# A change to a kernel

A Trainium2 kernel in raw Bass. Each change is traced through the code before it is run; then its result is given, and at the end why.

## The inputs

From the reference program:

~~~python
kernel_name = 'mk_adj_preln_d2_adj_r2_c246d4'
~~~

The reference program's inputs, by name, type and shape:

~~~text
x: float32 [32, 256, 512]
adj: float32 [256, 256]
L0_gnn_W_lang: float32 [512, 512]
L0_gnn_W_grav: float32 [512, 512]
L0_gnn_W_V: float32 [512, 512]
L0_gnn_W_O: float32 [512, 512]
L0_gnn_gate_logit: float32 []
L0_gnn_log_sigma: float32 []
L1_gnn_bias: float32 [512]
~~~

## The kernel

This version passes the check below.

~~~python
from contextlib import ExitStack
import concourse.bass as bass
from concourse import mybir
F32 = mybir.dt.float32
F32R = mybir.dt.float32r
ALU = mybir.AluOpType
ACT = mybir.ActivationFunctionType
P = 128
LN_EPS = 1e-5
EPS = 1e-8
def adjacency_block(nc, x, adj, w_lang_t, w_grav_t, w_v, w_o_t, gate_logit, log_sigma, bias, out):
    B, N, D = x.shape
    DC = D // P
    NC = N // P
    GP = 2
    C = GP * NC
    PAIRS = B // GP
    assert (D, N) == (512, 256) and PAIRS % 2 == 0 and PAIRS >= 4 and DC == C == 4
    x_pairs = x.rearrange("(p g) (k r) d -> p r (g k) d", g=GP, r=P)
    out_pairs = out.rearrange("(p g) (k r) d -> p r (g k) d", g=GP, r=P)
    with ExitStack() as ctx:
        def sb(name, shape, dt=F32):
            return ctx.enter_context(nc.sbuf_tensor(name, shape, dt))
        def hi_lo(name, shape):
            return [sb(name + "_hi", shape, F32R), sb(name + "_lo", shape, F32R)]
        def sem(name):
            return ctx.enter_context(nc.semaphore(name))
        ring = [ctx.enter_context(nc.psum_tensor(f"ring{j}", [P, 512], F32)) for j in range(3)]
        rows = ctx.enter_context(nc.psum_tensor("rows", [P, GP, N], F32))
        gram_l = [ctx.enter_context(nc.psum_tensor(f"gram_l{b}", [P, NC, N], F32)) for b in range(GP)]
        gram_g = [ctx.enter_context(nc.psum_tensor(f"gram_g{b}", [P, NC, N], F32)) for b in range(GP)]
        k_turned = gram_l
        PLACES = [(name, j) for name in ("zl_lo", "zg_lo", "x1_ready", "v_lo") for j in range(4)]
        TURNS_AND_OUTPUTS = [("hT_lo", 0), ("hT_lo", 1), ("out_ready", 0), ("hT_lo", 2), ("out_ready", 1), ("hT_lo", 3),
                             ("out_ready", 2), ("out_ready", 3)]
        PLACES += TURNS_AND_OUTPUTS
        assert len(PLACES) % 3 == 0
        def place_of(name, j):
            return PLACES.index((name, j))
        ident = sb("ident", [P, P])
        ones = sb("ones", [P, P])
        ones_r = sb("ones_r", [P, P], F32R)
        neg_half = sb("neg_half", [P, C])
        adj_raw = sb("adj_raw", [P, NC, N])
        mask = sb("mask", [P, NC, N])
        adj2 = hi_lo("adj2", [P, NC, N])
        bias_b = sb("bias_b", [P, D])
        scal = sb("scal", [P, 12])
        GATE, LSIG, E_GATE, SIGMA, DEN, W_L, W_G, TWO_S2, INV, NEG_INV = range(10)
        w_lang = hi_lo("w_lang", [P, DC, D])
        w_grav = hi_lo("w_grav", [P, DC, D])
        w_vo = hi_lo("w_vo", [P, DC, D])
        x_in = [sb(f"x_in{i}", [P, C, D]) for i in range(2)]
        x1 = sb("x1", [P, C, D])
        h = sb("h", [P, C, D])
        hT = hi_lo("hT", [P, DC, C * P])
        zl_parts = sb("zl_parts", [P, 2, DC, C * P], F32R)
        zg_parts = sb("zg_parts", [P, 2, DC, C * P], F32R)
        zl = [zl_parts[:, 1], zl_parts[:, 0]]
        zg = [zg_parts[:, 1], zg_parts[:, 0]]
        v = hi_lo("v", [P, C, D])
        kernels = sb("kernels", [P, 2 * GP, NC * N])
        kl = [kernels[:, b].rearrange("p (k n) -> p k n", k=NC) for b in range(GP)]
        kg = [kernels[:, GP + b].rearrange("p (k n) -> p k n", k=NC) for b in range(GP)]
        blocks_l = sb("blocks_l", [P, GP, 2, P])
        blocks_g = sb("blocks_g", [P, GP, 2, P])
        kT = [hi_lo(f"kT{b}", [P, NC, N]) for b in range(GP)]
        h1s = hi_lo("h1s", [P, C, D])
        sq_b = sb("sq_b", [P, GP, N])
        diag = hi_lo("diag", [P, C, P])
        unused = sb("unused", [P, 2, C, P], mybir.dt.bfloat16)
        def col(name, n=C, dt=F32):
            return sb("c_" + name, [P, n], dt)
        st0, st1 = sb("st0", [P, C, 6]), sb("st1", [P, C, 6])
        mv0, mv1 = sb("mv0", [P, C, 2]), sb("mv1", [P, C, 2])
        ve0, rs0, nm0 = col("ve0"), col("rs0"), col("nm0")
        ve1, rs1, nm1 = col("ve1"), col("rs1"), col("nm1")
        nrm2, nrm2c, rn, sq = col("nrm2"), col("nrm2c"), col("rn"), col("sq")
        rn_s = [col("rn_hi", dt=F32R), col("rn_lo", dt=F32R)]
        sq_s = [col("sq_hi", dt=F32R), col("sq_lo", dt=F32R)]
        sum_l, sum_g = col("sum_l"), col("sum_g")
        deg_l, degc_l, inv_l, fac_l = col("deg_l"), col("degc_l"), col("inv_l"), col("fac_l")
        degc_g, inv_g, fac_g = col("degc_g"), col("inv_g"), col("fac_g")
        raw_lang = kernels
        raw_v = x_in[1]
        raw_grav = raw_o = x1
        wv_s, wo_s = v, h1s
        names = """wait_carrier ld_x_0 ld_x_1 ld_x_2 ld_x_3 x_moved ld_adj ld_small ld_lang_0 ld_lang_1 ld_lang_2 ld_lang_3 ld_grav ld_wv ld_wo st_out_0 st_out_1 st_out_2 st_out_3
            c_ident c_ones c_mask c_adj2 c_exp c_col c_lang_hi c_lang_lo c_grav_hi c_grav_lo
            c_wv_hi c_wv_lo c_wo_hi c_wo_lo mm_wvo c_vo_hi c_vo_lo
            stat0 var0 rstd0 norm0 h_ready mm_t hT_hi hT_lo
            mm_zl zl_hi zl_lo mm_zg zg_hi zg_lo mm_v v_hi v_lo
            mm_gl blocks_l_out mm_fix_l fixed_l dg_l nrm_c rn_ready rn_split diag_l mm_bcl kl_mask kl_sum
            mm_gg blocks_g_out mm_fix_g fixed_g dg_g sq_split diag_g mm_bcg sqb y_lin y_dist kg_exp kg_sum
            col_l col_g kg_scaled k_ready mm_kt kT_hi kT_lo
            mm_o x1_ready stat1 var1 rstd1 norm1 h1_f h1_hi h1_lo x1_bias mm_l out_ready""".split()
        S = {n: sem(n) for n in names}
        def after(eng, name, per, p, n):
            value = per * p + n
            if isinstance(value, int) and value <= 0:
                return
            eng.wait_ge(S[name], value)
        def standing_alone(eng):
            eng.sem_inc(S["wait_carrier"], 1)
        f = lambda t: t.bitcast(F32)
        def pairs(eng, one_pair):
            one_pair(0, 0, first=True)
            with eng.Fori(0, (PAIRS - 2) // 2) as turn:
                one_pair(2 * turn + 1, 1)
                one_pair(2 * turn + 2, 0)
            one_pair(PAIRS - 1, 1, last=True)
        def ring_bank(name, j):
            return ring[place_of(name, j) % 3]
        block = ctx.enter_context(nc.Block())
        @block.sync
        def _(sp):
            def load(p, par, c):
                sp.dma_start(x_in[par][:, c, :], x_pairs[p][:, c, :]).then_inc(S[f"ld_x_{c}"], 16)
            for c in range(C):
                load(0, 0, c)
            by_rows = lambda w: w.rearrange("(c r) e -> r c e", r=P)
            for j in range(DC):
                e = slice(j * P, (j + 1) * P)
                sp.dma_start(raw_lang[:, :, e], by_rows(w_lang_t)[:, :, e]).then_inc(S[f"ld_lang_{j}"], 16)
            sp.dma_start(raw_grav[:], by_rows(w_grav_t)).then_inc(S["ld_grav"], 16)
            sp.dma_start(raw_v[:], by_rows(w_v)).then_inc(S["ld_wv"], 16)
            sp.dma_start(adj_raw[:], by_rows(adj)).then_inc(S["ld_adj"], 16)
            sp.wait_ge(S["c_grav_lo"], 1)
            sp.dma_start(raw_o[:], by_rows(w_o_t)).then_inc(S["ld_wo"], 16)
            sp.wait_ge(S["c_wv_lo"], 1)
            for c in range(C):
                load(1, 1, c)
            def store(q, c):
                after(sp, "out_ready", C, q + 1, c + 1)
                sp.dma_start(out_pairs[q][:, c, :], x1[:, c, :]).then_inc(S[f"st_out_{c}"], 16)
            def one_pair(p, par, first=False, last=False):
                if not first:
                    for c in range(C):
                        if not last:
                            after(sp, "x_moved", C, p - 1, c + 1)
                            load(p + 1, 1 - par, c)
                    for c in range(C):
                        store(p - 1, c)
            pairs(sp, one_pair)
            for c in range(C):
                store(PAIRS - 1, c)
            for c in range(C):
                sp.wait_ge(S[f"st_out_{c}"], 16 + 16 * PAIRS)
        @block.tensor
        def _(pe):
            def product(dst, lhs, rhs, terms, then=None):
                todo = [(lhs(a, t), rhs(b, t)) for t in range(terms) for a, b in ((0, 0), (0, 1), (1, 0))]
                for n, (l, r) in enumerate(todo):
                    mm = pe.matmul(dst, l, r, start=(n == 0), stop=(n == len(todo) - 1))
                if then is not None:
                    mm.then_inc(S[then], 1)
            def bank(reader, j, p, prior=None):
                place = place_of(reader, j)
                name, j = PLACES[(place - 3) % len(PLACES)]
                ahead = {"hT_lo": 1, "x1_ready": -1}.get(name, 0)
                if prior is not None:
                    after(pe, *prior)
                else:
                    after(pe, name, 4, p + ahead - (place < 3), j + 1)
                return ring[place % 3]
            def turn_h_chunk(p, j, prior=None):
                if j == 0:
                    after(pe, "h_ready", C, p + 1, C)
                dst = bank("hT_lo", j, p, prior)
                for c in range(C):
                    mm = pe.transpose(dst[:, c * P:(c + 1) * P], h[:, c, j * P:(j + 1) * P], ident[:])
                mm.then_inc(S["mm_t"], 1)
            def project_z(p, reader, w, done, split=None):
                for j in range(DC):
                    dst = bank(reader, j, p)
                    if split is not None:
                        pe.wait_ge(S[split], j + 1)
                    product(dst[:], lambda a, t: w[a][:, t, j * P:(j + 1) * P], lambda b, t: hT[b][:, t, :], DC, done)
            def project_v(p, js, first):
                for j in js:
                    dst = bank("v_lo", j, p, ("c_vo_lo", 0, 0, DC) if first and j < 3 else None)
                    product(dst[:], lambda a, t: hT[a][:, t, j * P:(j + 1) * P], lambda b, t: w_vo[b][:, t, :], DC, "mm_v")
            def gram(dst, z, parts, b, done):
                c = NC * b
                product(dst[b][:, 0, :], lambda a, t: z[a][:, t, c * P:(c + 1) * P],
                        lambda a, t: z[a][:, t, b * N:(b + 1) * N], DC)
                for t in range(DC):
                    mm = pe.matmul(dst[b][:, 1, :], z[0][:, t, (c + 1) * P:(c + 2) * P],
                                   parts[:, :, t, (c + 1) * P:(c + 2) * P], start=(t == 0), stop=(t == DC - 1))
                mm.then_inc(S[done], 1)
            def mirror(p, dst, blocks, copied, done):
                for b in range(GP):
                    after(pe, copied, GP, p, b + 1)
                    pe.matmul(dst[b][:, 1, P:2 * P], blocks[:, b, 1, :], ident[:], is_transpose=True,
                              start=False, stop=True, skip_group_check=True)
                    pe.transpose(dst[b][:, 1, 0:P], blocks[:, b, 0, :], ident[:]).then_inc(S[done], 1)
            def spread(done):
                for a in range(2):
                    mm = pe.matmul(rows[:].rearrange("p a n -> p (a n)"), ones_r[:], diag[a][:].rearrange("p c r -> p (c r)"),
                                   start=(a == 0), stop=(a == 1))
                mm.then_inc(S[done], 1)
            def turn_k(q, bs=range(GP)):
                for b in bs:
                    after(pe, "k_ready", GP, q, b + 1)
                    for m in range(NC):
                        for k in range(NC):
                            mm = pe.transpose(k_turned[b][:, m, k * P:(k + 1) * P], kl[b][:, k, m * P:(m + 1) * P], ident[:])
                    mm.then_inc(S["mm_kt"], 1)
            def attend(p, prior=None, js=range(C)):
                for j in js:
                    b, k = divmod(j, NC)
                    dst = bank("x1_ready", j, p, prior if j < 3 else None)
                    after(pe, "kT_lo", GP, p - 1, b + 1)
                    product(dst[:], lambda a, t: kT[b][a][:, t, k * P:(k + 1) * P], lambda a, t: v[a][:, NC * b + t, :], NC, "mm_o")
            def convolve_chunk(p, j, prior=None):
                b, m = divmod(j, NC)
                dst = bank("out_ready", j, p, prior)
                after(pe, "h1_lo", C, p - 1, NC * (b + 1))
                product(dst[:], lambda a, t: adj2[a][:, t, m * P:(m + 1) * P], lambda a, t: h1s[a][:, NC * b + t, :], NC, "mm_l")
            def one_pair(p, par, first=False, last=False):
                after(pe, "hT_lo", DC, p, DC)
                if first:
                    project_z(p, "zl_lo", w_lang, "mm_zl", "c_lang_lo")
                    pe.wait_ge(S["c_grav_lo"], 1)
                    project_z(p, "zg_lo", w_grav, "mm_zg")
                    pe.wait_ge(S["c_wv_lo"], 1)
                    pe.wait_ge(S["c_wo_lo"], 1)
                    for j in range(DC):
                        dst = bank("x1_ready", j, p, ("c_vo_lo", 0, 0, 1) if j == 3 else None)
                        product(dst[:], lambda a, t: wv_s[a][:, t, j * P:(j + 1) * P], lambda b, t: wo_s[b][:, t, :], DC, "mm_wvo")
                else:
                    project_z(p, "zl_lo", w_lang, "mm_zl")
                    turn_k(p - 1)
                    project_z(p, "zg_lo", w_grav, "mm_zg")
                    attend(p)
                after(pe, "zl_lo", DC, p, DC)
                for b in range(GP):
                    gram(gram_l, zl, zl_parts, b, "mm_gl")
                after(pe, "zg_lo", DC, p, DC)
                for b in range(GP):
                    after(pe, "y_lin", GP, p - 1, b + 1)
                    gram(gram_g, zg, zg_parts, b, "mm_gg")
                mirror(p, gram_l, blocks_l, "blocks_l_out", "mm_fix_l")
                project_v(p, (0,), first)
                mirror(p, gram_g, blocks_g, "blocks_g_out", "mm_fix_g")
                project_v(p, (1,), first)
                after(pe, "diag_l", 2, p, 2)
                spread("mm_bcl")
                project_v(p, (2,), first)
                after(pe, "kl_sum", C, p, C)
                after(pe, "diag_g", 2, p, 2)
                spread("mm_bcg")
                project_v(p, (3,), first)
                for name, j in TURNS_AND_OUTPUTS:
                    if name == "hT_lo" and not last:
                        turn_h_chunk(p, j, ("v_lo", C, p, C) if first and j == 3 else None)
                    if name == "out_ready" and not first:
                        convolve_chunk(p, j, ("v_lo", C, p, C) if last and j in (1, 2) else None)
            pe.wait_ge(S["c_ident"], 2)
            for j in range(C):
                turn_h_chunk(-1, j)
            pe.wait_ge(S["c_ones"], 3)
            pairs(pe, one_pair)
            for b in range(GP):
                turn_k(PAIRS - 1, (b,))
                attend(PAIRS, ("out_ready", C, PAIRS - 1, C), (NC * b, NC * b + 1))
            for j in range(C):
                convolve_chunk(PAIRS, j, None if j == 3 else ("x1_ready", C, PAIRS - 1, 2 if j == 0 else C))
        @block.scalar
        def _(act):
            def round_hi(dst, src, done):
                act.activation(dst, src, ACT.Copy).then_inc(S[done], 1)
            def split_hi(p, made, place, dst, done, js=range(4)):
                for j in js:
                    after(act, made, 4, p, j + 1)
                    round_hi(dst[0][:, j, :], ring_bank(place, j)[:], done)
            def normalise_h(p, par):
                after(act, "norm0", 1, p, 1)
                after(act, "mm_t", DC, p - 1, DC)
                if not (isinstance(p, int) and p < 2):
                    after(act, "h1_lo", C, p - 2, C)
                for c in range(C):
                    act.activation(h[:, c, :], x_in[par][:, c, :], ACT.Relu, bias=nm0[:, c:c + 1],
                                   scale=rs0[:, c:c + 1]).then_inc(S["h_ready"], 1)
            def normalise_h1(q, cs=range(C), half=0):
                after(act, "norm1", 1, q, half + 1)
                for c in cs:
                    act.activation(h1s[0][:, c, :], x1[:, c, :], ACT.Relu, bias=nm1[:, c:c + 1],
                                   scale=rs1[:, c:c + 1]).then_inc(S["h1_hi"], 1)
            def copy_blocks(p, g, blocks, made, done):
                for b in range(GP):
                    after(act, made, GP, p, b + 1)
                    act.activation(blocks[:, b].rearrange("p a n -> p (a n)"),
                                   g[b][:].rearrange("p k n -> p (k n)")[:, P:3 * P], ACT.Copy).then_inc(S[done], 1)
            def copy_sq_rows(p):
                after(act, "mm_bcg", 1, p, 1)
                act.activation(sq_b[:], rows[:], ACT.Copy).then_inc(S["sqb"], 1)
            def gauss(q, b):
                after(act, "y_dist", C, q, NC * (b + 1))
                act.activation(kg[b][:], kg[b][:], ACT.Exp, scale=scal[:, NEG_INV:NEG_INV + 1]).then_inc(S["kg_exp"], 1)
            def scale_g(q, b):
                after(act, "col_g", 3 * GP, q, 3 * (b + 1))
                for k in range(NC):
                    c = NC * b + k
                    act.activation(kg[b][:, k, :], kg[b][:, k, :], ACT.Copy, scale=fac_g[:, c:c + 1]).then_inc(S["kg_scaled"], 1)
            def kernel_hi(q, bs=range(GP)):
                for b in bs:
                    after(act, "mm_kt", GP, q, b + 1)
                    round_hi(kT[b][0][:], k_turned[b][:], "kT_hi")
            normalise_h(0, 0)
            split_hi(0, "mm_t", "hT_lo", hT, "hT_hi")
            act.wait_ge(S["ld_small"], 48)
            act.activation(scal[:, E_GATE:E_GATE + 1], scal[:, GATE:GATE + 1], ACT.Exp, scale=-1.0).then_inc(S["c_exp"], 1)
            act.activation(scal[:, SIGMA:SIGMA + 1], scal[:, LSIG:LSIG + 1], ACT.Exp).then_inc(S["c_exp"], 1)
            act.wait_ge(S["ld_grav"], 16)
            round_hi(w_grav[0][:], raw_grav[:], "c_grav_hi")
            def one_pair(p, par, first=False, last=False):
                q = p - 1
                if first:
                    split_hi(p, "mm_zl", "zl_lo", zl, "zl_hi", (0, 1))
                    act.wait_ge(S["ld_wv"], 16)
                    round_hi(wv_s[0][:], raw_v[:], "c_wv_hi")
                    split_hi(p, "mm_zl", "zl_lo", zl, "zl_hi", (2, 3))
                    act.wait_ge(S["ld_wo"], 16)
                    round_hi(wo_s[0][:], raw_o[:], "c_wo_hi")
                    split_hi(p, "mm_zg", "zg_lo", zg, "zg_hi")
                    split_hi(0, "mm_wvo", "x1_ready", w_vo, "c_vo_hi")
                    copy_blocks(p, gram_l, blocks_l, "mm_gl", "blocks_l_out")
                    copy_blocks(p, gram_g, blocks_g, "mm_gg", "blocks_g_out")
                else:
                    gauss(q, 0)
                    gauss(q, 1)
                    split_hi(p, "mm_zl", "zl_lo", zl, "zl_hi", (0,))
                    scale_g(q, 0)
                    split_hi(p, "mm_zl", "zl_lo", zl, "zl_hi", (1,))
                    scale_g(q, 1)
                    split_hi(p, "mm_zl", "zl_lo", zl, "zl_hi", (2, 3))
                    kernel_hi(q)
                    split_hi(p, "mm_zg", "zg_lo", zg, "zg_hi")
                    copy_blocks(p, gram_l, blocks_l, "mm_gl", "blocks_l_out")
                    normalise_h1(q)
                    copy_blocks(p, gram_g, blocks_g, "mm_gg", "blocks_g_out")
                split_hi(p, "mm_v", "v_lo", v, "v_hi", (0, 1))
                if not last:
                    normalise_h(p + 1, 1 - par)
                split_hi(p, "mm_v", "v_lo", v, "v_hi", (2,))
                copy_sq_rows(p)
                split_hi(p, "mm_v", "v_lo", v, "v_hi", (3,))
                if not last:
                    split_hi(p + 1, "mm_t", "hT_lo", hT, "hT_hi")
            pairs(act, one_pair)
            last_pair = PAIRS - 1
            gauss(last_pair, 0)
            gauss(last_pair, 1)
            scale_g(last_pair, 0)
            kernel_hi(last_pair, (0,))
            scale_g(last_pair, 1)
            kernel_hi(last_pair, (1,))
            for b in range(GP):
                normalise_h1(last_pair, (NC * b, NC * b + 1), half=b)
        @block.vector
        def _(dve):
            def rest_lo(dst, src, hi, done):
                dve.tensor_tensor(dst, src, f(hi), ALU.subtract).then_inc(S[done], 1)
            def split_lo(p, made, place, dst, done, js=range(4)):
                for j in js:
                    after(dve, made, 4, p, j + 1)
                    rest_lo(dst[1][:, j, :], ring_bank(place, j)[:], dst[0][:, j, :], done)
            def statistics(src, st, made, cs):
                for c in cs:
                    dve.bn_stats(st[:, c, :], src[:, c, :]).then_inc(S[made], 1)
            def load_statistics(p, par, cs):
                for c in cs:
                    after(dve, f"ld_x_{c}", 16, p, 16)
                    statistics(x_in[par], st0, "stat0", (c,))
            def mean_variance(p, st, mv, made, var, cs=range(C)):
                after(dve, made, C, p, cs[-1] + 1)
                standing_alone(dve)
                for c in cs:
                    dve.bn_aggr(mv[:, c, :], st[:, c, :]).then_inc(S[var], 1)
            def shift(p, mv, rs, nm, rstd, norm, cs=range(C), half=0):
                after(dve, rstd, 2, p, 2 * half + 2)
                at = slice(cs[0], cs[-1] + 1)
                dve.scalar_tensor_tensor(out=nm[:, at], in0=mv[:, at, 0], scalar=-1.0, in1=rs[:, at],
                                         op0=ALU.mult, op1=ALU.mult).then_inc(S[norm], 1)
            def complete(p, g, blocks, made, done):
                for b in range(GP):
                    after(dve, made, GP, p, b + 1)
                    block_11 = g[b][:, 1, P:2 * P]
                    dve.tensor_tensor(block_11, block_11, blocks[:, b, 1, :], ALU.add).then_inc(S[done], 1)
            def diagonals(p, kind, g, dst, made, done):
                for b in range(GP):
                    after(dve, made, GP, p, b + 1)
                    for k in range(NC):
                        c = NC * b + k
                        dve.tensor_tensor_reduce(unused[:, kind, c, :], g[b][:, k, k * P:(k + 1) * P], ident[:], 1.0, 0.0,
                                                 ALU.mult, ALU.add, dst[:, c:c + 1]).then_inc(S[done], 1)
            def mask_cosine(p, b):
                dve.scalar_tensor_tensor(out=kl[b][:], in0=gram_l[b][:], scalar=0.0, in1=mask[:],
                                         op0=ALU.max, op1=ALU.mult).then_inc(S["kl_mask"], 1)
            def sum_cosine(p):
                after(dve, "mm_bcl", 1, p, 1)
                for c in range(C):
                    b, k = divmod(c, NC)
                    after(dve, "kl_mask", GP, p, b + 1)
                    dve.tensor_tensor_reduce(kl[b][:, k, :], kl[b][:, k, :], rows[:, b, :], 1.0, 0.0,
                                             ALU.mult, ALU.add, sum_l[:, c:c + 1]).then_inc(S["kl_sum"], 1)
            def factor_l(p):
                n = 4
                after(dve, "kl_sum", C, p, C)
                dve.tensor_tensor(deg_l[:], rn[:], sum_l[:], ALU.mult).then_inc(S["col_l"], 1)
                after(dve, "col_l", n, p, 1)
                dve.tensor_scalar(degc_l[:], deg_l[:], EPS, None, ALU.max).then_inc(S["col_l"], 1)
                after(dve, "col_l", n, p, 2)
                dve.reciprocal(inv_l[:], degc_l[:]).then_inc(S["col_l"], 1)
                after(dve, "col_l", n, p, 3)
                dve.scalar_tensor_tensor(out=fac_l[:], in0=inv_l[:], scalar=scal[:, W_L:W_L + 1], in1=rn[:],
                                         op0=ALU.mult, op1=ALU.mult).then_inc(S["col_l"], 1)
            def distance(q, b):
                after(dve, "sqb", 1, q, 1)
                for k in range(NC):
                    ins = dve.scalar_tensor_tensor(out=kg[b][:, k, :], in0=gram_g[b][:, k, :], scalar=-2.0, in1=sq_b[:, b, :],
                                                   op0=ALU.mult, op1=ALU.add)
                ins.then_inc(S["y_lin"], 1)
                after(dve, "y_lin", GP, q, b + 1)
                for k in range(NC):
                    c = NC * b + k
                    dve.tensor_scalar(kg[b][:, k, :], kg[b][:, k, :], sq[:, c:c + 1], 0.0, ALU.add, ALU.max).then_inc(S["y_dist"], 1)
            def sum_gauss(q, b):
                after(dve, "kg_exp", GP, q, b + 1)
                cs = slice(NC * b, NC * b + NC)
                for k in range(NC):
                    c = NC * b + k
                    dve.tensor_tensor_reduce(kg[b][:, k, :], kg[b][:, k, :], mask[:, k, :], 1.0, 0.0,
                                             ALU.mult, ALU.add, sum_g[:, c:c + 1]).then_inc(S["kg_sum"], 1)
                n = 3 * GP
                after(dve, "kg_sum", C, q, NC * (b + 1))
                dve.tensor_scalar(degc_g[:, cs], sum_g[:, cs], EPS, None, ALU.max).then_inc(S["col_g"], 1)
                after(dve, "col_g", n, q, 3 * b + 1)
                dve.reciprocal(inv_g[:, cs], degc_g[:, cs]).then_inc(S["col_g"], 1)
                after(dve, "col_g", n, q, 3 * b + 2)
                dve.tensor_scalar(fac_g[:, cs], inv_g[:, cs], scal[:, W_G:W_G + 1], None, ALU.mult).then_inc(S["col_g"], 1)
            def mix(q, b):
                after(dve, "col_l", 4, q, 4)
                for k in range(NC):
                    c = NC * b + k
                    after(dve, "kg_scaled", C, q, c + 1)
                    ins = dve.scalar_tensor_tensor(out=kl[b][:, k, :], in0=kl[b][:, k, :], scalar=fac_l[:, c:c + 1],
                                                   in1=kg[b][:, k, :], op0=ALU.mult, op1=ALU.add)
                ins.then_inc(S["k_ready"], 1)
            def kernel_lo(q, bs=range(GP)):
                for b in bs:
                    after(dve, "kT_hi", GP, q, b + 1)
                    rest_lo(kT[b][1][:], k_turned[b][:], kT[b][0][:], "kT_lo")
            def residual(q, cs=range(C)):
                for c in cs:
                    after(dve, "mm_o", C, q, c + 1)
                    after(dve, "x_moved", C, q, c + 1)
                    dve.tensor_tensor(x1[:, c, :], x1[:, c, :], ring_bank("x1_ready", c)[:], ALU.add).then_inc(S["x1_ready"], 1)
                    after(dve, "x1_ready", C, q, c + 1)
                    statistics(x1, st1, "stat1", (c,))
            def affine_h1(q, cs=range(C), half=0):
                after(dve, "norm1", 1, q, half + 1)
                for c in cs:
                    dve.tensor_scalar(h[:, c, :], x1[:, c, :], rs1[:, c:c + 1], nm1[:, c:c + 1],
                                      ALU.mult, ALU.add).then_inc(S["h1_f"], 1)
            def split_h1(q, cs=range(C)):
                for c in cs:
                    after(dve, "h1_f", C, q, c + 1)
                    after(dve, "h1_hi", C, q, c + 1)
                    dve.scalar_tensor_tensor(out=h1s[1][:, c, :], in0=h[:, c, :], scalar=0.0, in1=f(h1s[0][:, c, :]),
                                             op0=ALU.max, op1=ALU.subtract).then_inc(S["h1_lo"], 1)
            def finish(q, cs=range(C)):
                for c in cs:
                    after(dve, "x1_bias", C, q, c + 1)
                    after(dve, "mm_l", C, q, c + 1)
                    dve.tensor_tensor(x1[:, c, :], x1[:, c, :], ring_bank("out_ready", c)[:], ALU.add).then_inc(S["out_ready"], 1)
            dve.sem_inc(S["out_ready"], C)
            for c in range(C):
                dve.sem_inc(S[f"st_out_{c}"], 16)
            dve.memset(ones[:], 1.0).then_inc(S["c_ones"], 1)
            dve.memset(neg_half[:], -0.5).then_inc(S["c_ones"], 1)
            dve.wait_ge(S["c_ones"], 1)
            dve.tensor_copy(ones_r[:], ones[:]).then_inc(S["c_ones"], 1)
            for c in range(C):
                dve.wait_ge(S[f"ld_x_{c}"], 16)
                statistics(x_in[0], st0, "stat0", (c,))
            mean_variance(0, st0, mv0, "stat0", "var0")
            shift(0, mv0, rs0, nm0, "rstd0", "norm0")
            for j in range(DC):
                e = slice(j * P, (j + 1) * P)
                dve.wait_ge(S[f"ld_lang_{j}"], 16)
                dve.tensor_copy(w_lang[0][:, :, e], raw_lang[:, :, e]).then_inc(S["c_lang_hi"], 1)
                dve.wait_ge(S["c_lang_hi"], j + 1)
                rest_lo(w_lang[1][:, :, e], raw_lang[:, :, e], w_lang[0][:, :, e], "c_lang_lo")
            split_lo(0, "hT_hi", "hT_lo", hT, "hT_lo")
            dve.wait_ge(S["c_grav_hi"], 1)
            rest_lo(w_grav[1][:], raw_grav[:], w_grav[0][:], "c_grav_lo")
            dve.wait_ge(S["ld_adj"], 16)
            squares = blocks_g[:].rearrange("p b a n -> p b (a n)")
            dve.tensor_tensor(squares, adj_raw[:], adj_raw[:], ALU.mult).then_inc(S["c_adj2"], 1)
            dve.wait_ge(S["c_adj2"], 1)
            dve.tensor_copy(adj2[0][:], squares).then_inc(S["c_adj2"], 1)
            dve.wait_ge(S["c_adj2"], 2)
            rest_lo(adj2[1][:], squares, adj2[0][:], "c_adj2")
            s = lambda i: scal[:, i:i + 1]
            dve.wait_ge(S["c_exp"], 2)
            steps = [
                lambda: dve.tensor_scalar(s(DEN), s(E_GATE), 1.0, None, ALU.add),
                lambda: dve.reciprocal(s(W_L), s(DEN)),
                lambda: dve.tensor_scalar(s(W_G), s(W_L), -1.0, 1.0, ALU.mult, ALU.add),
                lambda: dve.scalar_tensor_tensor(out=s(TWO_S2), in0=s(SIGMA), scalar=2.0, in1=s(SIGMA), op0=ALU.mult, op1=ALU.mult),
                lambda: dve.reciprocal(s(INV), s(TWO_S2)),
                lambda: dve.tensor_scalar(s(NEG_INV), s(INV), -1.0, None, ALU.mult),
            ]
            for n, step in enumerate(steps):
                step().then_inc(S["c_col"], 1)
                dve.wait_ge(S["c_col"], n + 1)
            def one_pair(p, par, first=False, last=False):
                q = p - 1
                if first:
                    split_lo(p, "zl_hi", "zl_lo", zl, "zl_lo", (0, 1))
                    dve.wait_ge(S["c_wv_hi"], 1)
                    rest_lo(wv_s[1][:], raw_v[:], wv_s[0][:], "c_wv_lo")
                    split_lo(p, "zl_hi", "zl_lo", zl, "zl_lo", (2, 3))
                    dve.wait_ge(S["c_wo_hi"], 1)
                    rest_lo(wo_s[1][:], raw_o[:], wo_s[0][:], "c_wo_lo")
                    split_lo(p, "zg_hi", "zg_lo", zg, "zg_lo")
                    split_lo(0, "c_vo_hi", "x1_ready", w_vo, "c_vo_lo")
                    load_statistics(1, 1, range(C))
                    mean_variance(1, st0, mv0, "stat0", "var0")
                    shift(1, mv0, rs0, nm0, "rstd0", "norm0")
                    dve.wait_ge(S["c_mask"], 2)
                else:
                    distance(q, 0)
                    distance(q, 1)
                    split_lo(p, "zl_hi", "zl_lo", zl, "zl_lo", (0,))
                    sum_gauss(q, 0)
                    sum_gauss(q, 1)
                    split_lo(p, "zl_hi", "zl_lo", zl, "zl_lo", (1,))
                    mix(q, 0)
                    mix(q, 1)
                    split_lo(p, "zl_hi", "zl_lo", zl, "zl_lo", (2, 3))
                    kernel_lo(q)
                    split_lo(p, "zg_hi", "zg_lo", zg, "zg_lo", (0, 1))
                    if not last:
                        load_statistics(p + 1, 1 - par, (0, 1))
                    split_lo(p, "zg_hi", "zg_lo", zg, "zg_lo", (2,))
                    if not last:
                        load_statistics(p + 1, 1 - par, (2, 3))
                        mean_variance(p + 1, st0, mv0, "stat0", "var0")
                    split_lo(p, "zg_hi", "zg_lo", zg, "zg_lo", (3,))
                    if not last:
                        shift(p + 1, mv0, rs0, nm0, "rstd0", "norm0")
                    residual(q)
                    mean_variance(q, st1, mv1, "stat1", "var1")
                    shift(q, mv1, rs1, nm1, "rstd1", "norm1")
                    affine_h1(q)
                    split_h1(q, (0,))
                complete(p, gram_l, blocks_l, "mm_fix_l", "fixed_l")
                diagonals(p, 0, gram_l, nrm2, "fixed_l", "dg_l")
                if not first:
                    split_h1(q, (1,))
                for b in range(GP):
                    mask_cosine(p, b)
                complete(p, gram_g, blocks_g, "mm_fix_g", "fixed_g")
                diagonals(p, 1, gram_g, sq, "fixed_g", "dg_g")
                if not first:
                    split_h1(q, (2, 3))
                split_lo(p, "v_hi", "v_lo", v, "v_lo", (0,))
                sum_cosine(p)
                split_lo(p, "v_hi", "v_lo", v, "v_lo", (1,))
                factor_l(p)
                split_lo(p, "v_hi", "v_lo", v, "v_lo", (2,))
                if last:
                    distance(p, 0)
                    distance(p, 1)
                split_lo(p, "v_hi", "v_lo", v, "v_lo", (3,))
                if last:
                    sum_gauss(p, 0)
                    mix(p, 0)
                    finish(q, (0, 1))
                    sum_gauss(p, 1)
                    finish(q, (2,))
                    mix(p, 1)
                    finish(q, (3,))
                else:
                    for name, j in TURNS_AND_OUTPUTS:
                        if name == "hT_lo":
                            split_lo(p + 1, "hT_hi", "hT_lo", hT, "hT_lo", (j,))
                        elif not first:
                            finish(q, (j,))
            pairs(dve, one_pair)
            last_pair = PAIRS - 1
            kernel_lo(last_pair, (0,))
            kernel_lo(last_pair, (1,))
            half = [(0, 1), (2, 3)]
            residual(last_pair, half[0])
            mean_variance(last_pair, st1, mv1, "stat1", "var1", half[0])
            residual(last_pair, (2,))
            shift(last_pair, mv1, rs1, nm1, "rstd1", "norm1", half[0], 0)
            residual(last_pair, (3,))
            mean_variance(last_pair, st1, mv1, "stat1", "var1", half[1])
            affine_h1(last_pair, half[0], 0)
            split_h1(last_pair, half[0])
            shift(last_pair, mv1, rs1, nm1, "rstd1", "norm1", half[1], 1)
            affine_h1(last_pair, half[1], 1)
            split_h1(last_pair, half[1])
            finish(last_pair)
        @block.gpsimd
        def _(pool):
            def rstd(p, mv, ve, rs, var, done, cs=range(C), half=0):
                at = slice(cs[0], cs[-1] + 1)
                after(pool, var, C, p, cs[-1] + 1)
                standing_alone(pool)
                pool.tensor_scalar(ve[:, at], mv[:, at, 1], LN_EPS, None, ALU.add).then_inc(S[done], 1)
                after(pool, done, 2, p, 2 * half + 1)
                pool.tensor_tensor(rs[:, at], ve[:, at], neg_half[:, at], ALU.pow).then_inc(S[done], 1)
            def diagonal_tiles(p, src, parts, split, done, tiles_used, pair):
                standing_alone(pool)
                pool.tensor_copy(parts[0][:], src[:]).then_inc(S[split], 1)
                after(pool, split, 2, p, 1)
                pool.tensor_tensor(parts[1][:], src[:], f(parts[0][:]), ALU.subtract).then_inc(S[split], 1)
                after(pool, tiles_used, 1, pair, 1)
                for a in range(2):
                    after(pool, split, 2, p, a + 1)
                    pool.tensor_tensor(diag[a][:], ident[:].unsqueeze(1).broadcast_to([P, C, P]),
                                       f(parts[a][:]).unsqueeze(2).broadcast_to([P, C, P]), ALU.mult).then_inc(S[done], 1)
            def add_bias(q, cs=range(C)):
                for c in cs:
                    after(pool, "h1_lo", C, q, c + 1)
                    pool.tensor_tensor(x1[:, c, :], x1[:, c, :], bias_b[:], ALU.add).then_inc(S["x1_bias"], 1)
            def inverse_norms(p):
                after(pool, "dg_l", C, p, C)
                standing_alone(pool)
                pool.tensor_scalar(nrm2c[:], nrm2[:], EPS * EPS, None, ALU.max).then_inc(S["nrm_c"], 1)
                after(pool, "nrm_c", 1, p, 1)
                after(pool, "col_l", 4, p - 1, 4)
                pool.tensor_tensor(rn[:], nrm2c[:], neg_half[:], ALU.pow).then_inc(S["rn_ready"], 1)
                after(pool, "rn_ready", 1, p, 1)
                diagonal_tiles(p, rn, rn_s, "rn_split", "diag_l", "mm_bcg", p - 1)
            def move_x(q, par):
                for c in range(C):
                    after(pool, f"st_out_{c}", 16, q, 16)
                    if c == 0:
                        after(pool, "h_ready", C, q, C)
                    standing_alone(pool)
                    pool.tensor_copy(x1[:, c, :], x_in[par][:, c, :]).then_inc(S["x_moved"], 1)
            pool.dma_start(scal[:, GATE:GATE + 1], gate_logit.to_broadcast([P, 1])).then_inc(S["ld_small"], 16)
            pool.dma_start(scal[:, LSIG:LSIG + 1], log_sigma.to_broadcast([P, 1])).then_inc(S["ld_small"], 16)
            pool.dma_start(bias_b[:], bias.unsqueeze(0).broadcast_to([P, D])).then_inc(S["ld_small"], 16)
            pool.memset(ident[:], 0.0).then_inc(S["c_ident"], 1)
            pool.wait_ge(S["c_ident"], 1)
            pool.affine_select(out=ident[:], in_=ident[:], compare_op=ALU.not_equal, fill=1.0, base=0,
                               pattern=[[-1, P]], channel_multiplier=1).then_inc(S["c_ident"], 1)
            pool.wait_ge(S["c_ones"], 2)
            rstd(0, mv0, ve0, rs0, "var0", "rstd0")
            pool.wait_ge(S["ld_adj"], 16)
            for k in range(NC):
                pool.affine_select(out=mask[:, k, :], in_=adj_raw[:, k, :], compare_op=ALU.not_equal, fill=0.0,
                                   base=k * P, pattern=[[-1, N]], channel_multiplier=1).then_inc(S["c_mask"], 1)
            def one_pair(p, par, first=False, last=False):
                q = p - 1
                if not first:
                    move_x(q, 1 - par)
                if not last:
                    rstd(p + 1, mv0, ve0, rs0, "var0", "rstd0")
                if not first:
                    rstd(q, mv1, ve1, rs1, "var1", "rstd1")
                inverse_norms(p)
                after(pool, "dg_g", C, p, C)
                diagonal_tiles(p, sq, sq_s, "sq_split", "diag_g", "mm_bcl", p)
                if not first:
                    add_bias(q)
            pairs(pool, one_pair)
            move_x(PAIRS - 1, 1)
            for b in range(GP):
                rstd(PAIRS - 1, mv1, ve1, rs1, "var1", "rstd1", (NC * b, NC * b + 1), half=b)
            add_bias(PAIRS - 1)
def kernel(**inputs):
    import numpy as _np
    import concourse.bacc as _bacc
    from concourse.bass_utils import run_bass_kernel_spmd as _run
    arrays = {
        "x": inputs["x"],
        "adj": inputs["adj"],
        "w_lang_t": _np.asarray(inputs["L0_gnn_W_lang"]).T,
        "w_grav_t": _np.asarray(inputs["L0_gnn_W_grav"]).T,
        "w_v": inputs["L0_gnn_W_V"],
        "w_o_t": _np.asarray(inputs["L0_gnn_W_O"]).T,
        "gate_logit": _np.asarray(inputs["L0_gnn_gate_logit"]).reshape(1, 1),
        "log_sigma": _np.asarray(inputs["L0_gnn_log_sigma"]).reshape(1, 1),
        "bias": inputs["L1_gnn_bias"],
    }
    nc = _bacc.Bacc("TRN2", target_bir_lowering=False, num_devices=1)
    arrays = {name: _np.ascontiguousarray(a) for name, a in arrays.items()}
    args = [nc.dram_tensor("in_" + name, a.shape, F32, kind="ExternalInput").ap() for name, a in arrays.items()]
    out = nc.dram_tensor("out", arrays["x"].shape, F32, kind="ExternalOutput").ap()
    adjacency_block(nc, *args, out)
    r = _run(nc, [{"in_" + name: a for name, a in arrays.items()}], core_ids=[0])
    return r.results[0]["out"]
~~~

## The check

Each version is built for the chip and then run in the instruction-level simulator with its race detector on. The run must end, and the outputs must be finite and agree with the reference within bounds. A version can fail by a data race, a semaphore race, a deadlock, NaN or inf, wrong values, a read of memory that it has not written, or a refusal by the build. The simulator fills memory that was never written with NaN and refuses most reads of bytes that still belong to an earlier tile.

## Change 1, to the kernel above

~~~diff
--- before.py
+++ after.py
@@ -33,7 +33,8 @@
         PLACES = [(name, j) for name in ("zl_lo", "zg_lo", "x1_ready", "v_lo") for j in range(4)]
         TURNS_AND_OUTPUTS = [("hT_lo", 0), ("hT_lo", 1), ("out_ready", 0), ("hT_lo", 2), ("out_ready", 1), ("hT_lo", 3),
                              ("out_ready", 2), ("out_ready", 3)]
-        PLACES += TURNS_AND_OUTPUTS
+        H_TURNED = {0: gram_l[0], 1: gram_l[1], 3: gram_l[0]}
+        PLACES += [place for place in TURNS_AND_OUTPUTS if place[0] != "hT_lo" or place[1] not in H_TURNED]
         assert len(PLACES) % 3 == 0
         def place_of(name, j):
             return PLACES.index((name, j))
@@ -110,7 +111,9 @@
                 one_pair(2 * turn + 2, 0)
             one_pair(PAIRS - 1, 1, last=True)
         def ring_bank(name, j):
-            return ring[place_of(name, j) % 3]
+            if name == "hT_lo" and j in H_TURNED:
+                return H_TURNED[j][:].rearrange("p k n -> p (k n)")
+            return ring[place_of(name, j) % 3][:]
         block = ctx.enter_context(nc.Block())
         @block.sync
         def _(sp):
@@ -166,7 +169,12 @@
             def turn_h_chunk(p, j, prior=None):
                 if j == 0:
                     after(pe, "h_ready", C, p + 1, C)
-                dst = bank("hT_lo", j, p, prior)
+                if j in H_TURNED:
+                    if j == 3:
+                        after(pe, "hT_lo", DC, p + 1, 1)
+                    dst = ring_bank("hT_lo", j)
+                else:
+                    dst = bank("hT_lo", j, p, prior)
                 for c in range(C):
                     mm = pe.transpose(dst[:, c * P:(c + 1) * P], h[:, c, j * P:(j + 1) * P], ident[:])
                 mm.then_inc(S["mm_t"], 1)
@@ -253,9 +261,9 @@
                 project_v(p, (3,), first)
                 for name, j in TURNS_AND_OUTPUTS:
                     if name == "hT_lo" and not last:
-                        turn_h_chunk(p, j, ("v_lo", C, p, C) if first and j == 3 else None)
+                        turn_h_chunk(p, j)
                     if name == "out_ready" and not first:
-                        convolve_chunk(p, j, ("v_lo", C, p, C) if last and j in (1, 2) else None)
+                        convolve_chunk(p, j, ("v_lo", C, p, C - 1) if last and j == 3 else None)
             pe.wait_ge(S["c_ident"], 2)
             for j in range(C):
                 turn_h_chunk(-1, j)
@@ -273,7 +281,7 @@
             def split_hi(p, made, place, dst, done, js=range(4)):
                 for j in js:
                     after(act, made, 4, p, j + 1)
-                    round_hi(dst[0][:, j, :], ring_bank(place, j)[:], done)
+                    round_hi(dst[0][:, j, :], ring_bank(place, j), done)
             def normalise_h(p, par):
                 after(act, "norm0", 1, p, 1)
                 after(act, "mm_t", DC, p - 1, DC)
@@ -365,7 +373,7 @@
             def split_lo(p, made, place, dst, done, js=range(4)):
                 for j in js:
                     after(dve, made, 4, p, j + 1)
-                    rest_lo(dst[1][:, j, :], ring_bank(place, j)[:], dst[0][:, j, :], done)
+                    rest_lo(dst[1][:, j, :], ring_bank(place, j), dst[0][:, j, :], done)
             def statistics(src, st, made, cs):
                 for c in cs:
                     dve.bn_stats(st[:, c, :], src[:, c, :]).then_inc(S[made], 1)
@@ -456,7 +464,7 @@
                 for c in cs:
                     after(dve, "mm_o", C, q, c + 1)
                     after(dve, "x_moved", C, q, c + 1)
-                    dve.tensor_tensor(x1[:, c, :], x1[:, c, :], ring_bank("x1_ready", c)[:], ALU.add).then_inc(S["x1_ready"], 1)
+                    dve.tensor_tensor(x1[:, c, :], x1[:, c, :], ring_bank("x1_ready", c), ALU.add).then_inc(S["x1_ready"], 1)
                     after(dve, "x1_ready", C, q, c + 1)
                     statistics(x1, st1, "stat1", (c,))
             def affine_h1(q, cs=range(C), half=0):
@@ -474,7 +482,7 @@
                 for c in cs:
                     after(dve, "x1_bias", C, q, c + 1)
                     after(dve, "mm_l", C, q, c + 1)
-                    dve.tensor_tensor(x1[:, c, :], x1[:, c, :], ring_bank("out_ready", c)[:], ALU.add).then_inc(S["out_ready"], 1)
+                    dve.tensor_tensor(x1[:, c, :], x1[:, c, :], ring_bank("out_ready", c), ALU.add).then_inc(S["out_ready"], 1)
             dve.sem_inc(S["out_ready"], C)
             for c in range(C):
                 dve.sem_inc(S[f"st_out_{c}"], 16)
~~~

### Trace

1. The hunks in order.
 - `PLACES` and `H_TURNED`: turns 0, 1 and 3 of h leave the three-bank ring for `gram_l[0]`, `gram_l[1]`, `gram_l[0]`.
 - `ring_bank`: returns an access pattern, and the gram bank for those turns.
 - `turn_h_chunk`: turn 3 waits on `hT_lo`; turn 2 still calls `bank`.
 - PE `one_pair`: the prior of turn 3 is dropped. In the last pair only output 3 gets a prior, `v_lo` up to C-1.
 - `split_hi`, `split_lo`, `residual`, `finish`: the `[:]` is dropped.
 - The tail calls of `attend` and `convolve_chunk` are untouched.

2. New table. Places 0..15 are as before: zl on banks 0,1,2,0; zg on 1,2,0,1; x1 on 2,0,1,2; v on 0,1,2,0. Then out0 = 16 (bank 1), hT2 = 17 (bank 2), out1 = 18 (bank 0), out2 = 19 (bank 1), out3 = 20 (bank 2). The length is 21, so the assert holds. The old table had out0 = 18 (bank 0), out1 = 20 (bank 2), out2 = 22 (bank 1), out3 = 23 (bank 2).

3. Shapes. `gram_l[b]` is [P, 2, 256] F32, and "p k n -> p (k n)" gives [P, 512], one 2 KiB bank. Transposes fill 4 x 128 columns. ACT and DVE may read PSUM, and the DVE subtraction has one PSUM input. Legal.

4. Is `gram_l` free when turn 0 writes it at the end of pair p? Its last readers are `diagonals` and `mask_cosine`. PE has passed `after(pe, "kl_sum", C, p, C)`, and `sum_cosine` waits for `kl_mask` before `kl_sum`. The ACT block copies were awaited by `mirror`. Closed.

5. Does turn 3 overwrite turn 0? It waits for `hT_lo` >= 4(p+1)+1, which DVE gives after its own read of turn 0, itself after ACT's `hT_hi`. At start-up p = -1 gives 1, supplied by `split_lo(0, ...)`. DVE needs only `mm_t` 1 and `hT_hi` 1 from that path, so there is no cycle. The next `turn_k` or `gram_l` write comes after `after(pe, "hT_lo", DC, p, DC)`. Closed.

6. Pair 0, start-up and pair 1. Start-up turn 2: place 14 gives 4(-1)+3 <= 0, no wait, bank 2 fresh. In pair 0, turn 2 waits for `v_lo` 3, the previous user of bank 2. In pair 1, zl0 on bank 0 has predecessor out1, wait value 2, already met by `dve.sem_inc(S["out_ready"], C)`. The real previous user is v3 of pair 0. Is that read over? PE waits for `hT_lo` 8, whose increments are issued on DVE after the split of v3. The Trainium skill's TensorE page calls ACT and DVE strict FIFO, and `distance` puts `y_lin` only on its second instruction yet guards both reads. Closed by the `hT_lo` wait.

7. Middle pair p. out0 waits for `v_lo` 4p+2 (v1, bank 1); turn 2 for 4p+3; out1 for 4p+4 (v3, bank 0); out2 for `out_ready` 4p+1, which is `finish(q, (0,))`, since the seed is 4; out3 for `hT_lo` 4(p+1)+3. The next zl0, zl1, zl2 wait for `out_ready` 4p+2, 4p+3, 4p+4. All match the banks. DVE runs the same order of turns and outputs, so the waits advance.

8. Last pair. Turn 2 is absent, so out3 on bank 2 takes the prior `v_lo` 4p+3, the split of v2. out0, out1 and out2 use the computed waits of step 7, all served. Closed.

9. Tail `attend`: x1 on banks 2,0,1,2. j < 3 waits for `out_ready` 4(PAIRS-1)+4, the end of `finish(PAIRS-2)`; j = 3 waits for `x1_ready` 4(PAIRS-1)+1, the reader of bank 2. Closed.

10. Tail `convolve_chunk(PAIRS, j, None if j == 3 else ("x1_ready", C, PAIRS - 1, 2 if j == 0 else C))`. For j = 0 the bank is now 1, last used by x1 chunk 2, while the prior counts only 2 residuals. Does it overtake residual 2? It also waits for `h1_lo` 4(PAIRS-1)+2, from `split_h1(last_pair, half[0])`, which follows `residual(last_pair, (3,))` on DVE. Closed by `h1_lo`.

11. j = 1: bank 0, last used by x1 chunk 1, with a wait for all four residuals. Closed.

12. j = 2: bank 1, the bank that j = 0 has just filled. Waits: `x1_ready` 4(PAIRS-1)+4 and `h1_lo` 4(PAIRS-1)+4. The reader of j = 0's result is `finish(last_pair)` chunk 0, which DVE issues after `split_h1(last_pair, half[1])`, exactly the instruction that completes `h1_lo`. That chunk waits for `mm_l` of chunk 0 and for `x1_bias`, neither of which concerns j = 2. PE waits for no `out_ready` of this pair. So the j = 2 matmul into bank 1, with `start=True`, and the DVE read of `ring_bank("out_ready", 0)` in bank 1 both follow the same increment with nothing between them. In the old table outputs 0, 1, 2 had banks 0, 2, 1 and the priors sufficed. This is an unordered write against a read of the same bytes and bank; the Trainium skill's PSUM page says such a meeting in one bank and quadrant raises PSUM_COLLISION.

13. j = 3: prior None, so `bank("out_ready", 3, PAIRS)` looks at place 17, ("hT_lo", 2), with ahead 1. The wait is 4(PAIRS+1)+3 = 4*PAIRS+7. `hT_lo` gets 4 at start-up and 4 in each of pairs 0..PAIRS-2, 4*PAIRS in all. The wait is never met, `mm_l` never reaches its last value, and `finish` chunk 3, the last store and SP stall. Formerly place 23 looked back at out1 and was served.

14. Weighing. Two faults are certain on every schedule: the missing order between the tail's output 0 read and output 2 write on bank 1, and the unmeetable `hT_lo` wait of output 3. PE issues output 2 before it reaches output 3's wait, and DVE's chunk 0 read needs nothing from output 3. Both racing accesses therefore execute before the run can stall, and the race detector should report first. The forecast is a data race, with a hang behind it if the race were not raised.

Verdict before the run: it fails with a data race (chance of passing: 2 in 100).

### Result

The version failed with a data race.

~~~text
PsumBankConflict: PSUM bank conflict (core 0): DVE READ(ring1) and the earlier PE WRITE(ring1) both use PSUM bank 1, partitions 0-31, and nothing orders them: the earlier instruction is PE instruction #4714 and engine DVE is only synchronized with PE instructions through #4702.
Prior Instruction I-1698 :  PE Matmult out=[dt.float32@ring1_set:[[512, 128], [1, 512]]] in=[dt.float32r@h1s_hi_set+1536:[[2048, 128], [1, 512]], dt.float32r@adj2_lo_set+256:[[512, 128], [1, 128]]] start_tensor_calc=False stop_tensor_calc=True tile_size=(128, 128) tile_position=(0, 0)  update:S[mm_l]++1
Current Instruction I-2992 : DVE TensorTensor wait:S[mm_l]>=61 out=[dt.float32@x1_set:[[2048, 128], [1, 512]]] in=[dt.float32@x1_set:[[2048, 128], [1, 512]], dt.float32@ring1_set:[[512, 128], [1, 512]]] op=AluOpType.add  update:S[out_ready]++1
~~~

## Trying a fix

Step 12 found this race. The write's `adj2_lo_set+256` and `h1s_hi_set+1536` give m = 0, b = 1, so it is output 2; the read waits for `mm_l` 61, output 0. Output 2 needs output 0's `out_ready`; step 13's output 3 needs `x1_ready`.

~~~diff
--- before.py
+++ after.py
@@ -274,5 +274,5 @@
                 attend(PAIRS, ("out_ready", C, PAIRS - 1, C), (NC * b, NC * b + 1))
             for j in range(C):
-                convolve_chunk(PAIRS, j, None if j == 3 else ("x1_ready", C, PAIRS - 1, 2 if j == 0 else C))
+                convolve_chunk(PAIRS, j, None if j == 2 else ("x1_ready", C, PAIRS - 1, 3 if j == 0 else C))
         @block.scalar
         def _(act):
~~~

Output 2 now waits for `out_ready` 4*PAIRS+1, which `finish(last_pair)` chunk 0 supplies without needing output 2. Output 3 waits for all four residuals, which cover bank 2, instead of the unmeetable `hT_lo` count. Output 0 names the third residual, the reader of bank 1, explicitly. The main risk is a fault elsewhere hidden by the early stop; pairs before the tail ran without a report, so passing is likely. Chance of passing: 94 in 100.

The patched version passed the check.

The pass confirms that output 2 may wait for `finish(last_pair)` chunk 0 without a deadlock, and that output 3's new wait is met; it was not run on a chip. The patch cures the fault. It gives up the overlap of output 2's matmuls with the addition of output 0. The 3 for output 0 only states an order that `h1_lo` already gave, and no run tested it alone.

## Why change 1 failed

The Trainium skill's PSUM page gives the deciding rule: two engines may not meet in one bank and quadrant, so something must order them. Before the change, places 18 and 22 put outputs 0 and 2 on banks 0 and 1, and the hand-written prior needed to cover only the residuals. A chip is exposed too (not run): output 2 can overwrite output 0 before it is added, and an overlap raises `PSUM_COLLISION`.

The trace in hindsight. Step 12 decided it and holds. Recounted: the 21 places; the banks in steps 2 and 7 to 11; the waits in steps 5 to 9.

Step 13 also holds by the code: place 20 looks back to place 17, and the message's wait for `mm_l` 61 = 4(PAIRS - 1) + 1 gives PAIRS = 16, so the tail waits for `hT_lo` 4·17 + 3 = 71, while 4 + 15·4 = 64 are given. That hang was never run, since the race was reported first. The patched version replaces this wait as well, and its run ended. The pass also agrees with steps 4 to 9, whose reuse of the gram banks and whose waits it keeps. No step rests on left-out lines.

To carry over. When a shared rotation of PSUM banks is changed, recompute bank and predecessor for every call outside the loop as well, above all where a hand-written prior replaces the computed wait or the predecessor is work that the tail never does.
